# A change to a kernel

A Trainium2 kernel in raw Bass. Each change is traced through the code before it is run; then its result is given, and at the end why.

## The inputs

From the reference program:

~~~python
kernel_name = 'mk_dlrm_tower_d1_rec_r8_64daf3'
~~~

The reference program's inputs, by name, type and shape:

~~~text
r_dense_output: float32 [2048, 128]
ids: int32 [2048, 26]
tbl_0: float32 [12500, 128]
tbl_1: float32 [1250, 128]
tbl_2: float32 [125000, 128]
tbl_3: float32 [1000, 128]
tbl_4: float32 [12500, 128]
tbl_5: float32 [1000, 128]
tbl_6: float32 [1000, 128]
tbl_7: float32 [1000, 128]
tbl_8: float32 [1000, 128]
tbl_9: float32 [1250, 128]
tbl_10: float32 [1250, 128]
tbl_11: float32 [1000, 128]
tbl_12: float32 [12500, 128]
tbl_13: float32 [12500, 128]
tbl_14: float32 [1250, 128]
tbl_15: float32 [1000, 128]
tbl_16: float32 [12500, 128]
tbl_17: float32 [12500, 128]
tbl_18: float32 [1000, 128]
tbl_19: float32 [1250, 128]
tbl_20: float32 [1000, 128]
tbl_21: float32 [12500, 128]
tbl_22: float32 [1250, 128]
tbl_23: float32 [12500, 128]
tbl_24: float32 [1250, 128]
tbl_25: float32 [1250, 128]
W_top1: float32 [607, 512]
b_top1: float32 [512]
W_top2: float32 [512, 256]
b_top2: float32 [256]
W_top3: float32 [256, 1]
~~~

## The kernel

This version passes the check below.

~~~python
from contextlib import ExitStack
import concourse.bass as bass
import numpy as np
from concourse import mybir
P = 128
B, D = 2048, 128
TABLES = 26
SLOTS = TABLES + 1
TILES = B // P
BLOCK_TILES = 4
BLOCKS = TILES // BLOCK_TILES
BLOCK = BLOCK_TILES * P
PAIR = 2 * P
ONEHOT_TABLES = [3, 5, 6, 7, 8, 11]
GATHERED = [t for t in range(TABLES) if t not in ONEHOT_TABLES]
ONE, GATH = len(ONEHOT_TABLES), len(GATHERED)
SLOT_TABLES = GATHERED + ONEHOT_TABLES
VOCAB = 1000
CHUNKS = 8
CHUNK_ROWS = VOCAB // CHUNKS
HALF = CHUNKS // 2
HALVES = 2
ONEHOT_BUFFERS = 3
UNITS_OH = 2 * ONE
FILLS = UNITS_OH // 2
START_FILLS = ONE // 2 + 1
assert ONE == 6, "the order of the steps below counts on it"
BESIDE = [ONE - 2, ONE - 4]
TR_SLOTS = 1 + GATH
TR_GROUPS = [range(s, min(s + 4, TR_SLOTS)) for s in range(0, TR_SLOTS, 4)]
SHARE = 4
STRIDE = P // SHARE
SIDE = SLOTS - 1
ROWS = STRIDE * (SHARE - 1) + SIDE
QUADS = P // SHARE
GRAM_UNIT = 8
UNITS = QUADS // GRAM_UNIT
PAIRS = SLOTS * (SLOTS - 1) // 2
COLUMNS = -(-(PAIRS + 1) // 3) * 3
KP = COLUMNS // 3
H1, H2 = 512, 256
N1 = H1 // P
PARTS = {False: {1: (0, BLOCK_TILES)}, True: {0: (0, 2), 1: (2, 2)}}
PAIR_UNITS = 4
SPLIT_PRODUCTS = [(0, 0), (1, 0), (0, 1)]
BANKS = 3
def turns(last):
    single, double = [], []
    for h in range(2):
        v = h * ONE
        gathers = not (last and h == 1)
        single += [("slots", 2 * h, g) for g in range(len(TR_GROUPS))]
        single += [("onehot", v + x) for x in range(2) if gathers]
        single += [("slots", 2 * h + 1, g) for g in range(len(TR_GROUPS))]
        single += [("onehot", v + x) for x in range(2, ONE) if gathers]
        double += [("gram", t, u) for t in (2 * h, 2 * h + 1) for u in range(UNITS)]
        if h in PARTS[last]:
            first, tiles = PARTS[last][h]
            single += [("pairsT", first, k) for k in range(3)] + [("h2", first, m) for m in range(tiles // 2)]
            double += [("pairs", first, n) for n in range(PAIR_UNITS)] + [("h1", first, n) for n in range(2)]
    mailboxes = {f"bank{k}": single[k::BANKS] for k in range(BANKS)}
    return mailboxes | {f"banks{k}": double[k::2] for k in range(2)}
USES = {last: turns(last) for last in (False, True)}
MAILBOXES = list(USES[False])
MAILBOX_OF = {last: {use: m for m in MAILBOXES for use in USES[last][m]} for last in (False, True)}
START_USES = {m: len(range(int(m[-1]), ONE, BANKS)) if m.startswith("bank") and m[:5] != "banks" else 0
              for m in MAILBOXES}
def pair_base(g):
    return g * (g - 1) // 2
def unit_slots(n):
    slots = list(range(8 * n + 1, min(8 * n + 9, SLOTS)))
    half = len(slots) // 2
    return [(g, k if k < half else 4 + k - half) for k, g in enumerate(slots)]
def build(nc, dense, ids, ids_t, tables, w1, w2, b2, w3, y):
    f32, f32r, f16, i32 = mybir.dt.float32, mybir.dt.float32r, mybir.dt.float16, mybir.dt.int32
    ALU = mybir.AluOpType
    ACT = mybir.ActivationFunctionType
    dense_v = dense.rearrange("(p t) d -> p t d", t=TILES)
    ids_v = ids.rearrange("(p t) f -> p t f", t=TILES)
    ctx = ExitStack()
    with ctx:
        def sb(name, shape, dt=f32):
            return ctx.enter_context(nc.sbuf_tensor(name, shape, dt))
        def sem(name):
            return ctx.enter_context(nc.semaphore(name))
        emb = sb("emb", [P, BLOCK_TILES, TR_SLOTS, D])
        emb_t = sb("emb_t", [P, 2, P, STRIDE])
        staged = sb("staged", [P, 2, P, ONE])
        ids_sb = sb("ids_sb", [P, BLOCK_TILES, TABLES], i32)
        hi = sb("hi", [CHUNK_ROWS, ONE, CHUNKS, D], f32r)
        lo = sb("lo", [CHUNK_ROWS, ONE, CHUNKS, D], f32r)
        onehot = sb("onehot", [CHUNK_ROWS, ONEHOT_BUFFERS, HALF, PAIR], f32r)
        ids_f = sb("ids_f", [ONE, B], f16)
        pick = sb("pick", [ONE, ONE], f16)
        row_i = sb("row_i", [P, CHUNKS], i32)
        row_f = sb("row_f", [P, CHUNKS])
        ident = sb("ident", [P, P])
        gram = sb("gram", [P, BLOCK_TILES, QUADS, SIDE])
        pairs = sb("pairs", [P, SHARE, COLUMNS])
        top_in = sb("top_in", [P, 4, 2, BLOCK], f32r)
        w1_sb = [sb(f"w1_{part}", [P, 4, H1], f32r) for part in ("hi", "lo")]
        w2_sb = [sb(f"w2_{part}", [P, N1, H2], f32r) for part in ("hi", "lo")]
        w3_sb = sb("w3_sb", [P, H2])
        b2_sb = sb("b2_sb", [P, H2])
        h2 = sb("h2", [P, 2, H2])
        y_block = sb("y_block", [P, BLOCK_TILES])
        y_sb = sb("y_sb", [P, TILES])
        dense_in = [top_in[:, 0, a, :] for a in range(2)]
        pairs_in = [top_in[0:KP, 1:4, a, :] for a in range(2)]
        h1_in = [[top_in[:, k, a, :] for k in (1, 2, 0, 3)] for a in range(2)]
        emb_t_row = emb_t[:, :, :, :].rearrange("p a b c -> p (a b c)")
        raw = emb_t_row[0:CHUNK_ROWS, 0:ONE * CHUNKS * D].rearrange("p (k c d) -> p k c d", k=ONE, c=CHUNKS)
        ids_raw = emb_t_row[0:ONE, ONE * CHUNKS * D:ONE * CHUNKS * D + B].bitcast(i32)
        w2_raw = emb[:, 2, :, :].rearrange("p s d -> p (s d)")[:, 0:N1 * H2].rearrange("p (k n) -> p k n", k=N1)
        w1_raw = emb[:, 3, :, :].rearrange("p s d -> p (s d)")[:, 0:5 * H1].rearrange("p (k n) -> p k n", k=5)
        bank_ps = [ctx.enter_context(nc.psum_tensor(f"bank_ps{k}", [P, 4, P], f32)) for k in range(BANKS)]
        ids_ps = ctx.enter_context(nc.psum_tensor("ids_ps", [P, 2, PAIR], f32))
        gram_ps = [ctx.enter_context(nc.psum_tensor(f"gram_ps{k}", [P, GRAM_UNIT, P], f32)) for k in range(2)]
        ids_ready = [sem(f"ids_ready{i}") for i in range(BLOCK_TILES)]
        dense_ready = [sem(f"dense_ready{i}") for i in range(BLOCK_TILES)]
        gathered = [sem(f"gathered{i}") for i in range(BLOCK_TILES)]
        raw_ready = [sem(f"raw_ready{k}") for k in range(ONE)]
        ids_t_ready = sem("ids_t_ready")
        w1_ready = sem("w1_ready")
        w2_ready = sem("w2_ready")
        vectors_ready = sem("vectors_ready")
        hi_made = sem("hi_made")
        lo_made = sem("lo_made")
        ids_f_made = sem("ids_f_made")
        zeroed = sem("zeroed")
        consts_made = sem("consts_made")
        rows_made = sem("rows_made")
        pads_made = sem("pads_made")
        w1_summed = sem("w1_summed")
        w_hi_made = sem("w_hi_made")
        w_lo_made = sem("w_lo_made")
        dense_hi_made = sem("dense_hi_made")
        dense_lo_made = sem("dense_lo_made")
        pairs_hi_made = sem("pairs_hi_made")
        h1_hi_made = sem("h1_hi_made")
        ids_spread = sem("ids_spread")
        onehot_ready = sem("onehot_ready")
        onehot_used = sem("onehot_used")
        moved = sem("moved")
        h2_biased = sem("h2_biased")
        h2_folded = sem("h2_folded")
        y_ready = sem("y_ready")
        y_stored = sem("y_stored")
        gather_begun, spread_begun = sem("gather_begun"), sem("spread_begun")
        full = {m: sem(f"{m}_full") for m in MAILBOXES}
        taken = {m: sem(f"{m}_taken") for m in MAILBOXES}
        takers = {m: 2 if m.startswith("banks") else 1 for m in MAILBOXES}
        def wait_full(eng, at, use):
            b, last = at
            m = MAILBOX_OF[last][use]
            filled = [[x for x in USES[z][m] if x[0] != "onehot"] for z in (False, last)]
            eng.wait_ge(full[m], b * len(filled[0]) + (filled[1].index(use) + 1))
        def takes(at, use, more):
            b, last = at
            m = MAILBOX_OF[last][use]
            return b * (takers[m] * len(USES[False][m])) \
                + takers[m] * (START_USES[m] + USES[last][m].index(use) + more)
        def wait_empty(eng, at, use):
            eng.wait_ge(taken[MAILBOX_OF[at[1]][use]], takes(at, use, 1))
        def wait_taken(eng, at, use):
            eng.wait_ge(taken[MAILBOX_OF[at[1]][use]], takes(at, use, 2))
        def halves(at, v):
            return at[0] * (HALVES * UNITS_OH) + HALVES * (ONE + v)
        def bank(at, use):
            m = MAILBOX_OF[at[1]][use]
            return bank_ps[int(m[-1])], full[m], taken[m]
        def banks(at, use):
            m = MAILBOX_OF[at[1]][use]
            return gram_ps[int(m[-1])], full[m], taken[m]
        def row(ps):
            return ps.rearrange("n g c -> n (g c)")
        block = ctx.enter_context(nc.Block())
        def load_raw(eng, k):
            table = tables[ONEHOT_TABLES[k]].rearrange("(p c) d -> p c d", c=CHUNKS)
            for rows in (slice(0, 112), slice(112, CHUNK_ROWS)):
                eng.dma_start(raw[rows, k, :, :], table[rows, :, :]).then_inc(raw_ready[k], 16)
        @block.sync
        def _(sp):
            def load_tile(t, i):
                sp.dma_start(ids_sb[:, i:i + 1, :], ids_v[:, bass.ds(t, 1), :]).then_inc(ids_ready[i], 16)
                sp.dma_start(emb[:, i, 0:1, :], dense_v[:, bass.ds(t, 1), :]).then_inc(dense_ready[i], 16)
            load_tile(0, 0)
            for k in range(1, ONE, 2):
                load_raw(sp, k)
            load_tile(1, 1)
            sp.dma_start(w2_raw, w2.rearrange("(k p) n -> p k n", p=P)).then_inc(w2_ready, 16)
            sp.dma_start(w1_raw[:, 3, :], w1[0:D, :]).then_inc(w1_ready, 16)
            sp.dma_start(w1_raw[:, 4, :], w1[D + COLUMNS:D + COLUMNS + D, :]).then_inc(w1_ready, 16)
            sp.dma_start(w1_raw[0:KP, 0:3, :], w1[D:D + COLUMNS, :].rearrange("(k p) n -> p k n", p=KP))\
              .then_inc(w1_ready, 16)
            for i, parts in ((2, 1), (3, 3)):
                sp.wait_ge(w_hi_made, parts)
                sp.wait_ge(w_lo_made, parts)
                load_tile(i, i)
            with sp.Fori(1, BLOCKS) as b:
                for i in range(BLOCK_TILES):
                    wait_taken(sp, (b - 1, False), ("slots", i, len(TR_GROUPS) - 1))
                    load_tile(b * BLOCK_TILES + i, i)
            sp.wait_ge(y_ready, BLOCKS + 1)
            sp.dma_start(y.rearrange("(p t) o -> p (t o)", t=TILES), y_sb[:, :]).then_inc(y_stored, 16)
            sp.wait_ge(y_stored, 16)
        @block.gpsimd
        def _(pool):
            pool.memset(ident[:, :], 0.0).then_inc(zeroed, 1)
            pool.memset(pick[:, :], 0.0).then_inc(zeroed, 1)
            pool.iota(row_i[:, :], pattern=[[1, CHUNKS]], base=0, channel_multiplier=CHUNKS).then_inc(consts_made, 1)
            pool.wait_ge(zeroed, 2)
            pool.affine_select(out=ident[:, :], in_=ident[:, :], compare_op=ALU.not_equal, fill=1.0, base=0,
                               pattern=[[-1, P]], channel_multiplier=1).then_inc(consts_made, 1)
            pool.affine_select(out=pick[:, :], in_=pick[:, :], compare_op=ALU.not_equal, fill=1.0, base=0,
                               pattern=[[-1, ONE]], channel_multiplier=1).then_inc(consts_made, 1)
            with pool.Fori(0, BLOCKS) as b:
                for i in range(BLOCK_TILES):
                    pool.wait_ge(ids_ready[i], b * 16 + 16)
                    pool.sem_inc(gather_begun, 1)
                    for s, t in enumerate(GATHERED):
                        pool.indirect_dma_start(
                            emb[:, i, 1 + s, :], None, tables[t],
                            bass.IndirectOffsetOnAxis(ap=ids_sb[:, i, t:t + 1], axis=0),
                        ).then_inc(gathered[i], 16)
        @block.scalar
        def _(act):
            act.dma_start(ids_raw, ids_t).then_inc(ids_t_ready, 16)
            for k in range(0, ONE, 2):
                load_raw(act, k)
            act.dma_start(b2_sb[:, :], b2.rearrange("(a n) -> a n", a=1).to_broadcast([P, H2])).then_inc(vectors_ready, 16)
            act.dma_start(w3_sb[:, :], w3.rearrange("(a n) o -> a (n o)", a=1).to_broadcast([P, H2]))\
               .then_inc(vectors_ready, 16)
            for k in range(ONE):
                act.wait_ge(raw_ready[k], 32)
                act.activation(hi[:, k, :, :], raw[:, k, :, :], ACT.Copy).then_inc(hi_made, 1)
            def stage(ps, u, free):
                act.activation(staged[:, :, :, u], ps[:, 0:2, :], ACT.Copy).then_inc(free, 1)
            for u in range(ONE):
                act.wait_ge(onehot_used, HALVES * (u + 1))
                stage(bank_ps[u % BANKS], u, taken[f"bank{u % BANKS}"])
            act.wait_ge(w2_ready, 16)
            act.activation(w2_sb[0][:, :, :], w2_raw, ACT.Copy).then_inc(w_hi_made, 1)
            act.wait_ge(w1_ready, 3 * 16)
            act.activation(w1_sb[0][0:KP, 0:3, :], w1_raw[0:KP, 0:3, :], ACT.Copy).then_inc(w_hi_made, 1)
            act.wait_ge(w1_summed, 1)
            act.activation(w1_sb[0][:, 3, :], w1_raw[:, 3, :], ACT.Copy).then_inc(w_hi_made, 1)
            act.wait_ge(pads_made, 3)
            def run_block(at):
                def take_onehot(v):
                    ps, _, free = bank(at, ("onehot", v))
                    act.wait_ge(onehot_used, halves(at, v + 1))
                    stage(ps, v % ONE, free)
                def move_staged(i):
                    act.activation(emb_t[:, i % 2, :, TR_SLOTS:SLOTS], staged[:, i % 2, :, :], ACT.Copy)\
                       .then_inc(moved, 1)
                def take_slots(i):
                    for g, slots in enumerate(TR_GROUPS):
                        use = ("slots", i, g)
                        ps, _, free = bank(at, use)
                        wait_full(act, at, use)
                        if g == 0:
                            act.activation(dense_in[0][:, i * P:(i + 1) * P], ps[:, 0, :], ACT.Copy)\
                               .then_inc(dense_hi_made, 1)
                        n = len(slots)
                        act.activation(emb_t[:, i % 2, :, slots[0]:slots[0] + n],
                                       ps[:, 0:n, :].rearrange("d f p -> d p f"), ACT.Copy).then_inc(free, 1)
                def take_gram(i, u):
                    use = ("gram", i, u)
                    ps, _, free = banks(at, use)
                    wait_full(act, at, use)
                    for j in (0, 1):
                        last = act.activation(
                            gram[STRIDE * j:STRIDE * j + SIDE, i, u * GRAM_UNIT:(u + 1) * GRAM_UNIT, :],
                            ps[STRIDE * j:STRIDE * j + SIDE, :, j * SIDE:(j + 1) * SIDE], ACT.Copy)
                    last.then_inc(free, 1)
                def take_pairs(first, tiles):
                    lanes = tiles * QUADS
                    for n in range(PAIR_UNITS):
                        use = ("pairs", first, n)
                        ps, _, free = banks(at, use)
                        wait_full(act, at, use)
                        for g, place in (x for x in unit_slots(n) if x[1] < 4):
                            last = act.activation(
                                pairs[0:lanes, :, pair_base(g):pair_base(g + 1)],
                                ps[0:lanes, place, :].rearrange("q (j f) -> q j f", j=SHARE)[:, :, 0:g], ACT.Copy)
                        last.then_inc(free, 1)
                def split_first_in(first, tiles):
                    lanes = tiles * QUADS
                    for k in range(3):
                        use = ("pairsT", first, k)
                        ps, _, _ = bank(at, use)
                        wait_full(act, at, use)
                        act.activation(pairs_in[0][:, k, 0:tiles * P].rearrange("k (q j) -> k q j", j=SHARE),
                                       ps[0:KP, :, 0:lanes].rearrange("k j q -> k q j"), ACT.Copy)\
                           .then_inc(pairs_hi_made, 1)
                def first_relu(first, tiles):
                    for n in range(2):
                        use = ("h1", first, n)
                        ps, _, _ = banks(at, use)
                        wait_full(act, at, use)
                        for k in range(2):
                            act.activation(h1_in[0][2 * n + k][:, 0:tiles * P],
                                           row(ps[:, 4 * k:4 * k + 4, :])[:, 0:tiles * P], ACT.Relu)\
                               .then_inc(h1_hi_made, 1)
                for h in range(2):
                    i, v = 2 * h, h * ONE
                    more = not (at[1] and h == 1)
                    top = h in PARTS[at[1]]
                    take_slots(i)
                    wait_taken(act, at, ("slots", i, len(TR_GROUPS) - 1))
                    move_staged(i)
                    move_staged(i + 1)
                    if more:
                        act.wait_ge(moved, at[0] * BLOCK_TILES + (i + 2))
                        take_onehot(v)
                    take_gram(i, 0)
                    take_gram(i, 1)
                    if more:
                        take_onehot(v + 1)
                    take_gram(i, 2)
                    take_slots(i + 1)
                    take_gram(i, 3)
                    beside = BESIDE[h] if more else 0
                    for u in range(UNITS):
                        if u < beside:
                            take_onehot(v + 2 + u)
                        take_gram(i + 1, u)
                    if top and not at[1]:
                        take_onehot(v + ONE - 2)
                    if top:
                        take_pairs(*PARTS[at[1]][h])
                        if not at[1]:
                            take_onehot(v + ONE - 1)
                        split_first_in(*PARTS[at[1]][h])
                        first_relu(*PARTS[at[1]][h])
            with act.Fori(0, BLOCKS - 1) as b:
                run_block((b, False))
            run_block((BLOCKS - 1, True))
        @block.vector
        def _(dve):
            dve.wait_ge(ids_t_ready, 16)
            dve.tensor_copy(ids_f[:, :], ids_raw).then_inc(ids_f_made, 1)
            dve.wait_ge(ids_f_made, 1)
            dve.memset(gram[:, :, :, :], 0.0).then_inc(pads_made, 1)
            dve.wait_ge(consts_made, 3)
            dve.tensor_copy(row_f[:, :], row_i[:, :]).then_inc(rows_made, 1)
            dve.wait_ge(rows_made, 1)
            def make_onehot(k, s, n):
                dve.tensor_tensor(
                    onehot[:, n % ONEHOT_BUFFERS, :, :],
                    ids_ps[0:CHUNK_ROWS, k, :].unsqueeze(1).to_broadcast([CHUNK_ROWS, HALF, PAIR]),
                    row_f[0:CHUNK_ROWS, s * HALF:(s + 1) * HALF].unsqueeze(2)
                    .to_broadcast([CHUNK_ROWS, HALF, PAIR]),
                    ALU.is_equal).then_inc(onehot_ready, 1)
            for u in range(ONE):
                dve.wait_ge(hi_made, u + 1)
                dve.tensor_tensor(lo[:, u, :, :], raw[:, u, :, :], hi[:, u, :, :].bitcast(f32), ALU.subtract)\
                   .then_inc(lo_made, 1)
                dve.wait_ge(ids_spread, u // 2 + 1)
                for s in range(HALVES):
                    n = HALVES * u + s
                    if n >= ONEHOT_BUFFERS:
                        dve.wait_ge(onehot_used, n + 1 - ONEHOT_BUFFERS)
                    make_onehot(u % 2, s, n)
            dve.wait_ge(lo_made, ONE)
            dve.memset(emb_t[:, :, :, SLOTS:STRIDE], 0.0).then_inc(pads_made, 1)
            dve.memset(pairs[:, :, PAIRS:PAIRS + 1], 1.0)
            dve.memset(pairs[:, :, PAIRS + 1:COLUMNS], 0.0).then_inc(pads_made, 1)
            def next_onehot(at, v, s):
                if v >= (ONE if at[1] else UNITS_OH + 2):
                    return
                if v % 2 == 0 and s == 0:
                    dve.wait_ge(ids_spread, at[0] * FILLS + (START_FILLS + v // 2))
                dve.wait_ge(onehot_used, halves(at, v) + (s + 1 - ONEHOT_BUFFERS))
                make_onehot(v % 2, s, HALVES * (ONE + v) + s)
            next_onehot((0, False), 0, 0)
            next_onehot((0, False), 0, 1)
            next_onehot((0, False), 1, 0)
            dve.wait_ge(w_hi_made, 1)
            dve.tensor_tensor(w2_sb[1][:, :, :], w2_raw, w2_sb[0][:, :, :].bitcast(f32), ALU.subtract)\
               .then_inc(w_lo_made, 1)
            dve.wait_ge(w1_ready, 3 * 16)
            dve.tensor_tensor(w1_raw[:, 3, :], w1_raw[:, 3, :], w1_raw[:, 4, :], ALU.add).then_inc(w1_summed, 1)
            dve.wait_ge(w_hi_made, 2)
            dve.tensor_tensor(w1_sb[1][0:KP, 0:3, :], w1_raw[0:KP, 0:3, :], w1_sb[0][0:KP, 0:3, :].bitcast(f32),
                              ALU.subtract).then_inc(w_lo_made, 1)
            dve.wait_ge(w_hi_made, 3)
            dve.wait_ge(w1_summed, 1)
            dve.tensor_tensor(w1_sb[1][:, 3, :], w1_raw[:, 3, :], w1_sb[0][:, 3, :].bitcast(f32), ALU.subtract)\
               .then_inc(w_lo_made, 1)
            dve.wait_ge(vectors_ready, 2 * 16)
            def run_block(at):
                def take_gram(i, u):
                    use = ("gram", i, u)
                    ps, _, free = banks(at, use)
                    wait_full(dve, at, use)
                    for j in (2, 3):
                        last = dve.tensor_copy(
                            gram[STRIDE * j:STRIDE * j + SIDE, i, u * GRAM_UNIT:(u + 1) * GRAM_UNIT, :],
                            ps[STRIDE * j:STRIDE * j + SIDE, :, j * SIDE:(j + 1) * SIDE])
                    last.then_inc(free, 1)
                def split_dense(i):
                    dve.wait_ge(dense_hi_made, at[0] * BLOCK_TILES + (i + 1))
                    wait_taken(dve, at, ("slots", i, 0))
                    dve.tensor_tensor(dense_in[1][:, i * P:(i + 1) * P], emb_t[:, i % 2, :, 0],
                                      dense_in[0][:, i * P:(i + 1) * P].bitcast(f32), ALU.subtract)\
                       .then_inc(dense_lo_made, 1)
                def take_pairs(first, tiles):
                    lanes = tiles * QUADS
                    for n in range(PAIR_UNITS):
                        use = ("pairs", first, n)
                        ps, _, free = banks(at, use)
                        wait_full(dve, at, use)
                        for g, place in (x for x in unit_slots(n) if x[1] >= 4):
                            last = dve.tensor_copy(
                                pairs[0:lanes, :, pair_base(g):pair_base(g + 1)],
                                ps[0:lanes, place, :].rearrange("q (j f) -> q j f", j=SHARE)[:, :, 0:g])
                        last.then_inc(free, 1)
                def split_first_in(first, tiles):
                    lanes = tiles * QUADS
                    for k in range(3):
                        ps, _, free = bank(at, ("pairsT", first, k))
                        dve.wait_ge(pairs_hi_made, at[0] * 3 + (3 * (first // 2 if at[1] else 0) + k + 1))
                        hi_part, lo_part = (pairs_in[a][:, k, 0:tiles * P].rearrange("k (q j) -> k q j", j=SHARE)
                                            for a in range(2))
                        dve.tensor_tensor(lo_part, ps[0:KP, :, 0:lanes].rearrange("k j q -> k q j"),
                                          hi_part.bitcast(f32), ALU.subtract).then_inc(free, 1)
                def first_relu(first, tiles):
                    for n in range(2):
                        ps, _, free = banks(at, ("h1", first, n))
                        for k in range(2):
                            dve.wait_ge(h1_hi_made, at[0] * 4 + (4 * (first // 2 if at[1] else 0) + 2 * n + k + 1))
                            last = dve.scalar_tensor_tensor(
                                h1_in[1][2 * n + k][:, 0:tiles * P], row(ps[:, 4 * k:4 * k + 4, :])[:, 0:tiles * P],
                                0.0, h1_in[0][2 * n + k][:, 0:tiles * P].bitcast(f32), ALU.max, ALU.subtract)
                        last.then_inc(free, 2)
                def last_layers(first, tiles):
                    for m in range(tiles // 2):
                        use = ("h2", first, m)
                        ps, _, free = bank(at, use)
                        wait_full(dve, at, use)
                        dve.wait_ge(h2_folded, at[0] * BLOCK_TILES + (first + 2 * m + 1))
                        dve.tensor_tensor(h2[:, :, :], ps[:, :, :].rearrange("p (t a) c -> p t (a c)", t=2),
                                          b2_sb[:, :].unsqueeze(1).to_broadcast([P, 2, H2]), ALU.add).then_inc(free, 1)
                        wait_taken(dve, at, use)
                        for k in range(2):
                            tile = first + 2 * m + k
                            dve.scalar_tensor_tensor(h2[:, k, :], h2[:, k, :], 0.0, w3_sb[:, :], ALU.max, ALU.mult,
                                                     accum_out=y_block[:, tile:tile + 1]).then_inc(h2_folded, 1)
                    dve.wait_ge(h2_folded, at[0] * BLOCK_TILES + (first + tiles + 1))
                    dve.tensor_copy(y_sb[:, bass.ds(at[0] * BLOCK_TILES + first, tiles)],
                                    y_block[:, first:first + tiles]).then_inc(y_ready, 1)
                for h in range(2):
                    i, v = 2 * h, h * ONE
                    more = not (at[1] and h == 1)
                    top = h in PARTS[at[1]]
                    def make(*which):
                        for x, s in which:
                            if more:
                                next_onehot(at, v + x, s)
                    split_dense(i)
                    make((1, 1))
                    take_gram(i, 0)
                    make((2, 0))
                    take_gram(i, 1)
                    make((2, 1), (3, 0))
                    take_gram(i, 2)
                    split_dense(i + 1)
                    take_gram(i, 3)
                    make((3, 1))
                    take_gram(i + 1, 0)
                    make((4, 0), (4, 1))
                    if h == 0:
                        make((5, 0))
                        take_gram(i + 1, 1)
                        make((5, 1))
                        take_gram(i + 1, 2)
                        make((6, 0), (6, 1))
                        take_gram(i + 1, 3)
                        make((7, 0))
                    else:
                        take_gram(i + 1, 1)
                        make((5, 0))
                        take_gram(i + 1, 2)
                        take_gram(i + 1, 3)
                        make((5, 1))
                    if top:
                        part = PARTS[at[1]][h]
                        ordinary = not at[1]
                        take_pairs(*part)
                        if ordinary:
                            make((6, 0))
                        split_first_in(*part)
                        if ordinary:
                            make((6, 1), (7, 0))
                        first_relu(*part)
                        last_layers(*part)
            dve.sem_inc(h2_folded, 1)
            with dve.Fori(0, BLOCKS - 1) as b:
                run_block((b, False))
            run_block((BLOCKS - 1, True))
        @block.tensor
        def _(pe):
            for m in MAILBOXES:
                pe.sem_inc(taken[m], takers[m])
            pe.wait_ge(consts_made, 3)
            pe.wait_ge(ids_f_made, 1)
            def spread(k, table, pair):
                return pe.matmul(ids_ps[:, k, :], pick[:, table:table + 1].to_broadcast([ONE, P]), ids_f[:, bass.ds(pair * PAIR, PAIR)],
                                 start=True, stop=True)
            def multiply(ps, u, n):
                for s in range(HALVES):
                    for c in range(HALF):
                        for part in (hi, lo):
                            chunk = s * HALF + c
                            last = pe.matmul(row(ps[:, 0:2, :]), part[:, u, chunk, :],
                                             onehot[:, (n + s) % ONEHOT_BUFFERS, c, :],
                                             start=chunk == 0 and part is hi, stop=chunk == CHUNKS - 1 and part is lo)
                    last.then_inc(onehot_used, 1)
                    if s == 0:
                        yield
            for u in range(ONE):
                if u == 0:
                    spread(0, 0, 0)
                    spread(1, 1, 0).then_inc(ids_spread, 1)
                elif u % 2 and u + 1 < ONE:
                    pe.wait_ge(onehot_ready, HALVES * (u + 1))
                    for k in range(2):
                        if u + 1 + k < ONE:
                            last = spread(k, u + 1 + k, 0)
                    last.then_inc(ids_spread, 1)
                pe.wait_ge(lo_made, u + 1)
                pe.wait_ge(taken[f"bank{u % BANKS}"], u // BANKS + 1)
                pe.wait_ge(onehot_ready, HALVES * u + 1)
                for _ in multiply(bank_ps[u % BANKS], u, HALVES * u):
                    pe.wait_ge(onehot_ready, HALVES * u + 2)
            pe.wait_ge(onehot_ready, HALVES * ONE)
            spread(0, 0, 1)
            spread(1, 1, 1).then_inc(ids_spread, 1)
            pe.wait_ge(pads_made, 3)
            def run_block(at):
                b, is_last = at
                def next_ids(v):
                    pe.wait_ge(onehot_ready, halves(at, v))
                    pe.sem_inc(spread_begun, 1)
                    for k in range(2):
                        if not is_last or v + k < ONE:
                            last = spread(k, (v + k) % ONE, b * 2 + (1 + (v + k) // ONE))
                    last.then_inc(ids_spread, 1)
                def onehot_gather(v):
                    use = ("onehot", v)
                    wait_empty(pe, at, use)
                    pe.wait_ge(onehot_ready, halves(at, v) + 1)
                    for _ in multiply(bank(at, use)[0], v % ONE, HALVES * (ONE + v)):
                        pe.wait_ge(onehot_ready, halves(at, v) + 2)
                def transpose_tile(i):
                    pe.wait_ge(gathered[i], b * (16 * GATH) + 16 * GATH)
                    pe.wait_ge(dense_ready[i], b * 16 + 16)
                    for g, slots in enumerate(TR_GROUPS):
                        use = ("slots", i, g)
                        ps, ready, _ = bank(at, use)
                        wait_empty(pe, at, use)
                        for s in slots:
                            last = pe.transpose(ps[:, s - slots[0], :], emb[:, i, s, :], ident[:, :])
                        last.then_inc(ready, 1)
                def gram_products(i, u):
                    use = ("gram", i, u)
                    ps, ready, _ = banks(at, use)
                    if u == 0:
                        for g in range(len(TR_GROUPS))[-BANKS:]:
                            wait_taken(pe, at, ("slots", i, g))
                        pe.wait_ge(moved, b * BLOCK_TILES + i + 1)
                    wait_empty(pe, at, use)
                    for k in range(GRAM_UNIT):
                        first = (u * GRAM_UNIT + k) * SHARE
                        quad = emb_t[:, i % 2, first:first + SHARE, :]
                        last = pe.matmul(ps[0:ROWS, k, 0:SHARE * SIDE], quad.rearrange("d j f -> d (j f)")[:, 0:ROWS],
                                         quad[:, :, 1:SLOTS], start=True, stop=True)
                    last.then_inc(ready, 1)
                def turn_products(first, tiles):
                    for u in (UNITS - 2, UNITS - 1):
                        wait_taken(pe, at, ("gram", first + tiles - 1, u))
                    for n in range(PAIR_UNITS):
                        use = ("pairs", first, n)
                        ps, ready, _ = banks(at, use)
                        wait_empty(pe, at, use)
                        for g, place in unit_slots(n):
                            last = pe.transpose(
                                ps[0:tiles * QUADS, place, :],
                                gram[:, first:first + tiles, :, g - 1].rearrange("f t q -> f (t q)"), ident[:, :])
                        last.then_inc(ready, 1)
                def turn_pairs(first, tiles):
                    lanes = tiles * QUADS
                    for n in (PAIR_UNITS - 2, PAIR_UNITS - 1):
                        wait_taken(pe, at, ("pairs", first, n))
                    for k in range(3):
                        use = ("pairsT", first, k)
                        ps, ready, _ = bank(at, use)
                        wait_empty(pe, at, use)
                        for j in range(SHARE):
                            last = pe.transpose(ps[0:KP, j, 0:lanes], pairs[0:lanes, j, k * KP:(k + 1) * KP],
                                                ident[0:lanes, 0:lanes])
                        last.then_inc(ready, 1)
                def first_layer(first, tiles):
                    cols = tiles * P
                    out = [row(banks(at, ("h1", first, n // 2))[0][:, 4 * (n % 2):4 * (n % 2) + 4, :])[:, 0:cols]
                           for n in range(N1)]
                    pe.wait_ge(w_lo_made, 3)
                    pe.wait_ge(dense_lo_made, b * BLOCK_TILES + (first + tiles))
                    for n in range(N1):
                        for w, x in SPLIT_PRODUCTS:
                            pe.matmul(out[n], w1_sb[w][:, 3, n * P:(n + 1) * P], dense_in[x][:, first * P:first * P + cols],
                                      start=(w, x) == (0, 0), stop=False)
                    for k in range(3):
                        wait_taken(pe, at, ("pairsT", first, k))
                        for n in range(N1):
                            for w, x in SPLIT_PRODUCTS:
                                last = pe.matmul(out[n], w1_sb[w][0:KP, k, n * P:(n + 1) * P],
                                                 pairs_in[x][:, k, 0:cols],
                                                 start=False, stop=k == 2 and (w, x) == SPLIT_PRODUCTS[-1])
                            if k == 2 and n % 2:
                                last.then_inc(banks(at, ("h1", first, n // 2))[1], 1)
                def second_layer(first, tiles):
                    for m in range(tiles // 2):
                        wait_empty(pe, at, ("h2", first, m))
                    for t in range(2):
                        for half in range(2):
                            if t == 0:
                                wait_taken(pe, at, ("h1", first, half))
                            for m in range(tiles // 2):
                                ps, ready, _ = bank(at, ("h2", first, m))
                                s = (2 * m + t) * P
                                for k in (2 * half, 2 * half + 1):
                                    for w, x in SPLIT_PRODUCTS:
                                        last = pe.matmul(row(ps[:, 2 * t:2 * t + 2, :]), h1_in[x][k][:, s:s + P],
                                                         w2_sb[w][:, k, :], start=k == 0 and (w, x) == (0, 0),
                                                         stop=k == N1 - 1 and (w, x) == SPLIT_PRODUCTS[-1])
                                if t == 1 and half == 1:
                                    last.then_inc(ready, 1)
                for h in range(2):
                    i, v = 2 * h, h * ONE
                    more = not (is_last and h == 1)
                    top = h in PARTS[is_last]
                    transpose_tile(i)
                    if more:
                        onehot_gather(v)
                    gram_products(i, 0)
                    if more:
                        next_ids(v + 2)
                    gram_products(i, 1)
                    if more:
                        onehot_gather(v + 1)
                    gram_products(i, 2)
                    transpose_tile(i + 1)
                    gram_products(i, 3)
                    beside = BESIDE[h] if more else 0
                    for u in range(UNITS):
                        if u == 1 and more:
                            next_ids(v + 4)
                        if u == 3 and h == 0 and not is_last:
                            next_ids(v + 6)
                        if u < beside:
                            onehot_gather(v + 2 + u)
                        gram_products(i + 1, u)
                    if top and not is_last:
                        onehot_gather(v + ONE - 2)
                    if top:
                        turn_products(*PARTS[is_last][h])
                        if not is_last:
                            next_ids(UNITS_OH)
                            onehot_gather(v + ONE - 1)
                        turn_pairs(*PARTS[is_last][h])
                        first_layer(*PARTS[is_last][h])
                        second_layer(*PARTS[is_last][h])
            with pe.Fori(0, BLOCKS - 1) as b:
                run_block((b, False))
            run_block((BLOCKS - 1, True))
def kernel(**inputs):
    import concourse.bacc as bacc
    from concourse.bass_utils import run_bass_kernel_spmd
    nc = bacc.Bacc("TRN2", target_bir_lowering=False, num_devices=1)
    arrays = {}
    def give(name, a):
        a = np.ascontiguousarray(a)
        arrays[name] = a
        return nc.dram_tensor(name, a.shape, mybir.dt.from_np(a.dtype), kind="ExternalInput").ap()
    ids = np.asarray(inputs["ids"])
    w1 = np.asarray(inputs["W_top1"])
    slot_feature = [0] + [1 + t for t in SLOT_TABLES]
    order = []
    for g in range(1, SLOTS):
        for f in range(g):
            i, j = sorted((slot_feature[f], slot_feature[g]))
            order.append(D + i * SLOTS - i * (i + 1) // 2 + j - i - 1)
    w1 = np.concatenate([w1[:D], w1[order], np.asarray(inputs["b_top1"])[None],
                         np.zeros((COLUMNS - PAIRS - 1, H1), w1.dtype), w1[D + PAIRS:]])
    ids_t = ids[:, ONEHOT_TABLES].reshape(P, TILES, ONE).transpose(2, 1, 0).reshape(ONE, B)
    args = [give("dense", inputs["r_dense_output"]), give("ids", ids), give("ids_t", ids_t)]
    args.append([give(f"table{t}", inputs[f"tbl_{t}"]) for t in range(TABLES)])
    args += [give("w1", w1), give("w2", inputs["W_top2"]),
             give("b2", inputs["b_top2"]), give("w3", inputs["W_top3"])]
    y = nc.dram_tensor("y", (B, 1), mybir.dt.float32, kind="ExternalOutput").ap()
    build(nc, *args, y)
    r = run_bass_kernel_spmd(nc, [arrays], core_ids=[0])
    return r.results[0]["y"]
~~~

## The check

Each version is built for the chip and then run in the instruction-level simulator with its race detector on. The run must end, and the outputs must be finite and agree with the reference within bounds. A version can fail by a data race, a semaphore race, a deadlock, NaN or inf, wrong values, a read of memory that it has not written, or a refusal by the build. The simulator fills memory that was never written with NaN and refuses most reads of bytes that still belong to an earlier tile.

## Change 1, to the kernel above

~~~diff
--- before.py
+++ after.py
@@ -29,12 +29,13 @@
 TR_SLOTS = 1 + GATH
 TR_GROUPS = [range(s, min(s + 4, TR_SLOTS)) for s in range(0, TR_SLOTS, 4)]
 SHARE = 4
-STRIDE = P // SHARE
 SIDE = SLOTS - 1
-ROWS = STRIDE * (SHARE - 1) + SIDE
+ROWS = SLOTS * SHARE - 1
+COPIES = [(j, SLOTS * j // 64 * 64, SLOTS * j + SIDE) for j in reversed(range(SHARE))]
 QUADS = P // SHARE
 GRAM_UNIT = 8
 UNITS = QUADS // GRAM_UNIT
+COPY_WAITS = (SHARE - 1) * UNITS * BLOCK_TILES
 PAIRS = SLOTS * (SLOTS - 1) // 2
 COLUMNS = -(-(PAIRS + 1) // 3) * 3
 KP = COLUMNS // 3
@@ -84,7 +85,7 @@
         def sem(name):
             return ctx.enter_context(nc.semaphore(name))
         emb = sb("emb", [P, BLOCK_TILES, TR_SLOTS, D])
-        emb_t = sb("emb_t", [P, 2, P, STRIDE])
+        emb_t = sb("emb_t", [P, 2, P, SLOTS])
         staged = sb("staged", [P, 2, P, ONE])
         ids_sb = sb("ids_sb", [P, BLOCK_TILES, TABLES], i32)
         hi = sb("hi", [CHUNK_ROWS, ONE, CHUNKS, D], f32r)
@@ -95,7 +96,7 @@
         row_i = sb("row_i", [P, CHUNKS], i32)
         row_f = sb("row_f", [P, CHUNKS])
         ident = sb("ident", [P, P])
-        gram = sb("gram", [P, BLOCK_TILES, QUADS, SIDE])
+        gram = sb("gram", [ROWS, BLOCK_TILES, QUADS, SIDE])
         pairs = sb("pairs", [P, SHARE, COLUMNS])
         top_in = sb("top_in", [P, 4, 2, BLOCK], f32r)
         w1_sb = [sb(f"w1_{part}", [P, 4, H1], f32r) for part in ("hi", "lo")]
@@ -110,7 +111,7 @@
         h1_in = [[top_in[:, k, a, :] for k in (1, 2, 0, 3)] for a in range(2)]
         emb_t_row = emb_t[:, :, :, :].rearrange("p a b c -> p (a b c)")
         raw = emb_t_row[0:CHUNK_ROWS, 0:ONE * CHUNKS * D].rearrange("p (k c d) -> p k c d", k=ONE, c=CHUNKS)
-        ids_raw = emb_t_row[0:ONE, ONE * CHUNKS * D:ONE * CHUNKS * D + B].bitcast(i32)
+        ids_raw = gram[0:ONE, :, :, :].bitcast(i32).rearrange("p t q g -> p (t q g)")[:, 0:B]
         w2_raw = emb[:, 2, :, :].rearrange("p s d -> p (s d)")[:, 0:N1 * H2].rearrange("p (k n) -> p k n", k=N1)
         w1_raw = emb[:, 3, :, :].rearrange("p s d -> p (s d)")[:, 0:5 * H1].rearrange("p (k n) -> p k n", k=5)
         bank_ps = [ctx.enter_context(nc.psum_tensor(f"bank_ps{k}", [P, 4, P], f32)) for k in range(BANKS)]
@@ -130,8 +131,10 @@
         zeroed = sem("zeroed")
         consts_made = sem("consts_made")
         rows_made = sem("rows_made")
-        pads_made = sem("pads_made")
+        columns_made = sem("columns_made")
         w1_summed = sem("w1_summed")
+        act_copied = sem("act_copied")
+        dve_copied = sem("dve_copied")
         w_hi_made = sem("w_hi_made")
         w_lo_made = sem("w_lo_made")
         dense_hi_made = sem("dense_hi_made")
@@ -245,7 +248,7 @@
             act.activation(w1_sb[0][0:KP, 0:3, :], w1_raw[0:KP, 0:3, :], ACT.Copy).then_inc(w_hi_made, 1)
             act.wait_ge(w1_summed, 1)
             act.activation(w1_sb[0][:, 3, :], w1_raw[:, 3, :], ACT.Copy).then_inc(w_hi_made, 1)
-            act.wait_ge(pads_made, 3)
+            act.wait_ge(columns_made, 1)
             def run_block(at):
                 def take_onehot(v):
                     ps, _, free = bank(at, ("onehot", v))
@@ -269,10 +272,12 @@
                     use = ("gram", i, u)
                     ps, _, free = banks(at, use)
                     wait_full(act, at, use)
-                    for j in (0, 1):
-                        last = act.activation(
-                            gram[STRIDE * j:STRIDE * j + SIDE, i, u * GRAM_UNIT:(u + 1) * GRAM_UNIT, :],
-                            ps[STRIDE * j:STRIDE * j + SIDE, :, j * SIDE:(j + 1) * SIDE], ACT.Copy)
+                    for n, (j, start, end) in enumerate(COPIES):
+                        if n:
+                            last.then_inc(act_copied, 1)
+                            act.wait_ge(act_copied, at[0] * COPY_WAITS + ((i * UNITS + u) * (SHARE - 1) + n))
+                        last = act.activation(gram[start:end, i, u * GRAM_UNIT:u * GRAM_UNIT + GRAM_UNIT // 2, :],
+                                              ps[start:end, 0:GRAM_UNIT // 2, j * SIDE:(j + 1) * SIDE], ACT.Copy)
                     last.then_inc(free, 1)
                 def take_pairs(first, tiles):
                     lanes = tiles * QUADS
@@ -283,7 +288,7 @@
                         for g, place in (x for x in unit_slots(n) if x[1] < 4):
                             last = act.activation(
                                 pairs[0:lanes, :, pair_base(g):pair_base(g + 1)],
-                                ps[0:lanes, place, :].rearrange("q (j f) -> q j f", j=SHARE)[:, :, 0:g], ACT.Copy)
+                                ps[0:lanes, place, 0:SHARE * SLOTS].rearrange("q (j f) -> q j f", j=SHARE)[:, :, 0:g], ACT.Copy)
                         last.then_inc(free, 1)
                 def split_first_in(first, tiles):
                     lanes = tiles * QUADS
@@ -342,7 +347,6 @@
             dve.wait_ge(ids_t_ready, 16)
             dve.tensor_copy(ids_f[:, :], ids_raw).then_inc(ids_f_made, 1)
             dve.wait_ge(ids_f_made, 1)
-            dve.memset(gram[:, :, :, :], 0.0).then_inc(pads_made, 1)
             dve.wait_ge(consts_made, 3)
             dve.tensor_copy(row_f[:, :], row_i[:, :]).then_inc(rows_made, 1)
             dve.wait_ge(rows_made, 1)
@@ -364,9 +368,8 @@
                         dve.wait_ge(onehot_used, n + 1 - ONEHOT_BUFFERS)
                     make_onehot(u % 2, s, n)
             dve.wait_ge(lo_made, ONE)
-            dve.memset(emb_t[:, :, :, SLOTS:STRIDE], 0.0).then_inc(pads_made, 1)
             dve.memset(pairs[:, :, PAIRS:PAIRS + 1], 1.0)
-            dve.memset(pairs[:, :, PAIRS + 1:COLUMNS], 0.0).then_inc(pads_made, 1)
+            dve.memset(pairs[:, :, PAIRS + 1:COLUMNS], 0.0).then_inc(columns_made, 1)
             def next_onehot(at, v, s):
                 if v >= (ONE if at[1] else UNITS_OH + 2):
                     return
@@ -395,10 +398,12 @@
                     use = ("gram", i, u)
                     ps, _, free = banks(at, use)
                     wait_full(dve, at, use)
-                    for j in (2, 3):
-                        last = dve.tensor_copy(
-                            gram[STRIDE * j:STRIDE * j + SIDE, i, u * GRAM_UNIT:(u + 1) * GRAM_UNIT, :],
-                            ps[STRIDE * j:STRIDE * j + SIDE, :, j * SIDE:(j + 1) * SIDE])
+                    for n, (j, start, end) in enumerate(COPIES):
+                        if n:
+                            last.then_inc(dve_copied, 1)
+                            dve.wait_ge(dve_copied, at[0] * COPY_WAITS + ((i * UNITS + u) * (SHARE - 1) + n))
+                        last = dve.tensor_copy(gram[start:end, i, u * GRAM_UNIT + GRAM_UNIT // 2:(u + 1) * GRAM_UNIT, :],
+                                               ps[start:end, GRAM_UNIT // 2:GRAM_UNIT, j * SIDE:(j + 1) * SIDE])
                     last.then_inc(free, 1)
                 def split_dense(i):
                     dve.wait_ge(dense_hi_made, at[0] * BLOCK_TILES + (i + 1))
@@ -415,7 +420,7 @@
                         for g, place in (x for x in unit_slots(n) if x[1] >= 4):
                             last = dve.tensor_copy(
                                 pairs[0:lanes, :, pair_base(g):pair_base(g + 1)],
-                                ps[0:lanes, place, :].rearrange("q (j f) -> q j f", j=SHARE)[:, :, 0:g])
+                                ps[0:lanes, place, 0:SHARE * SLOTS].rearrange("q (j f) -> q j f", j=SHARE)[:, :, 0:g])
                         last.then_inc(free, 1)
                 def split_first_in(first, tiles):
                     lanes = tiles * QUADS
@@ -538,7 +543,7 @@
             pe.wait_ge(onehot_ready, HALVES * ONE)
             spread(0, 0, 1)
             spread(1, 1, 1).then_inc(ids_spread, 1)
-            pe.wait_ge(pads_made, 3)
+            pe.wait_ge(columns_made, 1)
             def run_block(at):
                 b, is_last = at
                 def next_ids(v):
@@ -587,8 +592,9 @@
                         wait_empty(pe, at, use)
                         for g, place in unit_slots(n):
                             last = pe.transpose(
-                                ps[0:tiles * QUADS, place, :],
-                                gram[:, first:first + tiles, :, g - 1].rearrange("f t q -> f (t q)"), ident[:, :])
+                                ps[0:tiles * QUADS, place, 0:ROWS],
+                                gram[:, first:first + tiles, :, g - 1].rearrange("f t q -> f (t q)"),
+                                ident[0:ROWS, 0:ROWS])
                         last.then_inc(ready, 1)
                 def turn_pairs(first, tiles):
                     lanes = tiles * QUADS
~~~

### Trace

1. Hunks in order.
 - Constants: `STRIDE` goes, `ROWS = SLOTS * SHARE - 1`, new `COPIES` and `COPY_WAITS`.
 - `emb_t` inner extent 32 to 27. `gram` 128 partitions to `ROWS`. `ids_raw` moves from `emb_t_row` to `gram`.
 - Semaphores: `pads_made` becomes `columns_made`; `act_copied` and `dve_copied` are new.
 - ACT: waits `columns_made` 1; `take_gram` makes four copies of PSUM places 0..3, with waits; `take_pairs` reads columns 0:108.
 - DVE: the `gram` and `emb_t` pad memsets go; the second `pairs` memset increments `columns_made`; `take_gram` makes four copies of places 4..7; `take_pairs` as on ACT.
 - PE: waits `columns_made` 1; `turn_products` writes columns 0:ROWS with `ident[0:ROWS, 0:ROWS]`.

2. Constants by hand. SLOTS = 27, SIDE = 26, ROWS = 107. `COPIES` runs j = 3, 2, 1, 0: (3, 81//64*64 = 64, 107), (2, 0, 80), (1, 0, 53), (0, 0, 26). COPY_WAITS = 3*4*4 = 48. Starts are 64 (43 partitions) and 0 (at most 80 partitions), with source and destination equal. Start 64 stays inside the upper half, so the operand ranges are ordinary.

3. Does the matmul layout match? `quad` is [128, 4, 27], now wholly contiguous. Its flattened columns 0:107 put sample j, slot f at row 27j+f, the last being j=3, f=25. The moving side is 4*26 = 104 columns, with sample j, slot g at 26j+g-1. Output `ps[0:ROWS, k, 0:104]` is 416 bytes inside a 512-byte place. The wanted block for j is rows 27j..27j+25, columns 26j..26j+25.

4. Do the overlapping copies leave the right rows? j=3 writes 64..106 from columns 78:104. j=2 then writes 0..79 from 52:78, replacing 64..79. j=1 writes 0..52, j=0 writes 0..25. Final: 0..25 from j=0, 26..52 from j=1 (block 27..52), 53..79 from j=2 (block 54..79), 80..106 from j=3 (block 81..106). Each block is intact, and rows 26, 53 and 80 hold finite surplus products. The result depends on the write order, so it has to be enforced.

5. Is the order enforced? `last.then_inc(act_copied, 1)` is attached to the preceding copy, then `act.wait_ge(act_copied, at[0] * COPY_WAITS + ((i * UNITS + u) * (SHARE - 1) + n))`. Block 0, (0,0): waits 1, 2, 3 with exactly 1, 2, 3 increments issued. (0,1): 4, 5, 6. Middle, block 1, (2,1): 48 + 9*3 + n = 76..78; 48 + 27 = 75 precede. Last, block 3, (3,3): 144 + 45 + 3 = 192. ACT visits (i,0..3) and then (i+1,0..3) for i = 0, 2, so the order is monotone; DVE visits the same order with `dve_copied`. Each semaphore has one incrementing engine, and every wait needs all increments issued so far. No other increment can meet it, and nothing later is needed to release it. The increment goes on the copy itself, not on a nop, so it means completion.

6. Can the final `free` increment be early? It sits on the j=0 copy, issued only after the other three have completed. Each copy instruction carries one increment. The takers stay two per use, so `takes` still counts 2 for each bank-pair use.

7. Do ACT and DVE now meet in a PSUM bank? Both now cover all the quadrants. `gram_ps` is 8 places of 512 bytes, two 2 KiB banks. The three `bank_ps` and `ids_ps` occupy 8 KiB before it, so each pair starts on a bank boundary. ACT reads `0:GRAM_UNIT // 2`, bank one; DVE reads `GRAM_UNIT // 2:GRAM_UNIT`, bank two. The Trainium skill's page "PSUM — Partial Sum Buffer" makes two reads of one bank and quadrant a collision, while different banks run clean. In `take_pairs` ACT keeps places below 4 and DVE the rest, the same split. For the gram and pairs uses PE writes the pair only after `wait_empty`, which needs two takes of each earlier use.

8. In SBUF, for unit u, ACT writes q = 8u..8u+3 and DVE 8u+4..8u+7, disjoint bytes. Place k is quad 8u+k, so destination q matches. All 107 rows of every q are written.

9. `turn_products`: input is `gram[:, first:first+tiles, :, g-1]`, [107, tiles*32]; output [tiles*32, 107]; identity 107 by 107. Contraction 107 agrees on both operands. The elements are fp32, so the pairing rule for 1- and 2-byte transposes is not in play. PE waits for units 2 and 3 of the last tile, one in each bank pair. ACT and DVE handle earlier units first in order, and each unit's copies complete before the next semaphore step, so all `gram` rows are ready.

10. `take_pairs` views 108 columns as j=4, f=27, then takes `0:g`. The largest index is 81+25 = 106 for g=26; the unwritten column 107 is never touched. f < g and row 27j+f agree with step 3.

11. `ids_raw` in `gram`: 4*32*26 = 3328 words per partition, 2048 used on 6 partitions, 4 bytes each, so the bitcast keeps counts. The ACT queue's DMA writes it, and DVE waits `ids_t_ready` 16 before `tensor_copy(ids_f, ids_raw)`. Who overwrites it first? ACT's `take_gram(0,0)`, after `wait_full`, whose increment comes from PE after `pe.wait_ge(ids_f_made, 1)`. DVE itself also waited for `ids_f_made`. The chain covers the read. With the `gram` memset gone, no other early writer remains.

12. `raw` needs 6*8*128 = 6144 words; the `emb_t` row is 2*128*27 = 6912. It fits. The bytes may be overwritten only after the `lo` subtractions. ACT waits `columns_made` 1, incremented by a memset issued after `dve.wait_ge(lo_made, ONE)`. ACT's own reads for `hi` precede those subtractions through `hi_made`. The removed pad wait lost no ordering.

13. Was anything fed only by the removed memsets? `emb_t` slots 0..20 come from `take_slots`, 21..26 from `move_staged`, and the 27th column on is gone. `gram` is fully written before each transpose. The `pairs` column 351 memset has no increment, but the next DVE memset carries `columns_made`. A DVE queue is strict FIFO, so the increment on the later memset covers the earlier one; this pairing is untouched, and PE reads `pairs` very much later, after DVE's `take_pairs` increments too. No `pads_made` wait remains.

14. Reuse across blocks: a next-block `gram` copy needs a PE product issued after the earlier transposes, and PE matmuls complete in order. `emb_t` parity reuse still goes through the same PE order and the `slots` and `moved` waits. `split_dense` reads slot 0 with step 27, matching `take_slots`. SBUF shrinks, and the semaphore total is about 58.

15. Weighing: no fault was found. The riskiest access is the overlapping ACT and DVE writes to `gram` rows 64..79 and 0..52, closed by the `act_copied` and `dve_copied` waits. Next is `ids_raw` in `gram`, closed by `pe.wait_ge(ids_f_made, 1)`. Forecast: the version should end with right values and no race report.

Verdict before the run: it passes the check (chance of passing: 92 in 100).

### Result

The version passed the check.

## Why change 1 passed

A near version failed with a data race:

~~~text
RaceCondition: Single-core race (core 0)
WRITE(gram) without proper synchronization with prior op WRITE(gram) which is DVE instruction #32, but this WRITE is only synchronized with DVE instructions through #27.
Prior Instruction I-1069 : DVE TensorCopy wait:S[banks0_full]>=R[DVE_tmp_1066] out=[dt.float32@gram_set+213096:[[3328, 43], [1, 104]]] in=[dt.float32@gram_ps0_set+66126:[[1024, 43], [128, 4], [1, 26]]] 
Current Instruction I-1070 : DVE TensorCopy out=[dt.float32@gram_set+104:[[3328, 80], [1, 104]]] in=[dt.float32@gram_ps0_set+564:[[1024, 80], [128, 4], [1, 26]]] 
~~~

From that version to this one:

~~~diff
--- before.py
+++ after.py
@@ -36,4 +36,5 @@
 GRAM_UNIT = 8
 UNITS = QUADS // GRAM_UNIT
+COPY_WAITS = (SHARE - 1) * UNITS * BLOCK_TILES
 PAIRS = SLOTS * (SLOTS - 1) // 2
 COLUMNS = -(-(PAIRS + 1) // 3) * 3
@@ -133,4 +134,6 @@
         columns_made = sem("columns_made")
         w1_summed = sem("w1_summed")
+        act_copied = sem("act_copied")
+        dve_copied = sem("dve_copied")
         w_hi_made = sem("w_hi_made")
         w_lo_made = sem("w_lo_made")
@@ -270,5 +273,8 @@
                     ps, _, free = banks(at, use)
                     wait_full(act, at, use)
-                    for j, start, end in COPIES:
+                    for n, (j, start, end) in enumerate(COPIES):
+                        if n:
+                            last.then_inc(act_copied, 1)
+                            act.wait_ge(act_copied, at[0] * COPY_WAITS + ((i * UNITS + u) * (SHARE - 1) + n))
                         last = act.activation(gram[start:end, i, u * GRAM_UNIT:u * GRAM_UNIT + GRAM_UNIT // 2, :],
                                               ps[start:end, 0:GRAM_UNIT // 2, j * SIDE:(j + 1) * SIDE], ACT.Copy)
@@ -393,5 +399,8 @@
                     ps, _, free = banks(at, use)
                     wait_full(dve, at, use)
-                    for j, start, end in COPIES:
+                    for n, (j, start, end) in enumerate(COPIES):
+                        if n:
+                            last.then_inc(dve_copied, 1)
+                            dve.wait_ge(dve_copied, at[0] * COPY_WAITS + ((i * UNITS + u) * (SHARE - 1) + n))
                         last = dve.tensor_copy(gram[start:end, i, u * GRAM_UNIT + GRAM_UNIT // 2:(u + 1) * GRAM_UNIT, :],
                                                ps[start:end, GRAM_UNIT // 2:GRAM_UNIT, j * SIDE:(j + 1) * SIDE])
~~~

The riskiest place is the four overlapping copies in `take_gram`. `COPIES` gives rows 64..106 for j=3, then 0..79, 0..52 and 0..25. Rows 64..79 must end with the j=2 block and the lower rows with the block of the last copy that covers them, so the result depends on write order.

The near version issued the copies back to back. Its message names the first two DVE copies of a unit. One writes 43 partitions at `gram_set+213096`, which is 64*3328+104. The next writes 80 partitions at `gram_set+104`. They share rows 64..79 of the same 104 elements, and the second was synchronized with DVE only through #27, while the first is #32.

Here `last.then_inc(dve_copied, 1)` sits on each earlier copy, and `dve.wait_ge(dve_copied, ...)` precedes the next. The targets run from 1 to 192 with `COPY_WAITS` = 48, always equal to the increments issued so far. `act_copied` does the same for ACT, whose unguarded pair the message does not name; a report for it there is likely, but not run.

The deciding rule comes from the message: overlapping writes by two copies on one engine need proper synchronization between them, here a semaphore wait. The simulator pass does not settle what the chip would do without the waits.

The trace in hindsight. The forecast was right. Steps 4 and 5 decided it: step 4 showed that the final rows depend on write order, and step 5 matched every wait to its increments, recounted as 1..3, 76..78 and 192. Step 7's split by `GRAM_UNIT // 2` keeps ACT and DVE in different banks of `gram_ps`, and step 11's chain through `ids_f_made` covers `ids_raw` in `gram`. The clean run agrees with both. None rested on left-out lines.

To carry over. When a change replaces disjoint copies by overlapping ones whose order gives the result, check that each copy increments a semaphore that the next one waits on, or that an explicit drain stands between them, even on one engine, and count the targets of the waits over units, tiles and blocks.
